# A change to a kernel

A Trainium2 kernel in raw Bass. Each change is traced through the code before it is run; then its result is given, and at the end why.

## The inputs

The reference program's inputs, by name, type and shape:

~~~text
x: float32 [1, 256, 256]
ctx_1024: float32 [1, 4096, 256]
mask_BxS2_bf1: bool [1, 4096]
L0_xattn_ln_x_g: float32 [256]
L0_xattn_ln_x_b: float32 [256]
L0_xattn_ln_l_g: float32 [256]
L0_xattn_ln_l_b: float32 [256]
L0_xattn_qn_g: float32 [64]
L0_xattn_kn_g: float32 [64]
L0_xattn_Wq: float32 [256, 1024]
L0_xattn_Wkv: float32 [256, 2048]
L0_xattn_Wout: float32 [1024, 256]
L0_xattn_bout: float32 [256]
L0_attn_Wq: float32 [256, 256]
L0_attn_bq: float32 [256]
L0_attn_Wk: float32 [256, 256]
L0_attn_bk: float32 [256]
L0_attn_Wv: float32 [256, 256]
L0_attn_bv: float32 [256]
L0_attn_Wo: float32 [256, 256]
L0_attn_bo: float32 [256]
L0_attn_Wfc: float32 [256, 256]
L0_attn_bfc: float32 [256]
L0_attn_proj: float32 [44, 16]
L0_ffn_Wg: float32 [256, 8]
L0_ffn_W1: float32 [8, 256, 1024]
L0_ffn_b1: float32 [8, 1024]
L0_ffn_W2: float32 [8, 1024, 256]
L0_ffn_b2: float32 [8, 256]
L0_ffn_Ws1: float32 [256, 1024]
L0_ffn_bs1: float32 [1024]
L0_ffn_Ws2: float32 [1024, 256]
L0_ffn_bs2: float32 [256]
~~~

## The kernel

This version passes the check below. Parts that the changes do not touch are left out, as marked.

~~~python
from contextlib import ExitStack
import concourse.bass as bass
from concourse import mybir
ALU = mybir.AluOpType
ACT = mybir.ActivationFunctionType
AX_X = mybir.AxisListType.X
F32 = mybir.dt.float32
F32R = mybir.dt.float32r
U32 = mybir.dt.uint32
P = 128
D = 256
KD = D // P
NQ = 256
QT = NQ // P
NCTX = 4096
CT = NCTX // P
NT = CT + QT
H = 16
DH = 64
INNER = H * DH
HQ = 4
NQUAD = H // HQ
QW = HQ * DH
NTILES = NQUAD * NT
GT = 4
NG = CT // GT
LN_EPS = 1e-5
RMS_FLOOR = 1e-8
# ... lines 29 to 40 left out
NORM_LINKS = 2
class Turn:
# ... lines 43 to 50 left out
    def slot(self):
        return self.c % self.per
    @property
    def lap(self):
        return self.c // self.per if self.i is None else self.i + self.c // self.per
def run(eng, body, first, end, per):
    turns = (end - first) // per
    if turns > 1:
        with eng.Fori(0, turns) as i:
            for c in range(per):
                body(Turn(first + c, per, i))
        first += turns * per
    for c in range(first, end):
        body(Turn(c, per))
def perceiver_kernel(nc, a, out, only_attention=False):
    xn_dram = nc.dram_tensor("xn_parts", (NT, P, KD * 2 * P), F32).ap()
    with ExitStack() as outer:
        def sem(name):
            return outer.enter_context(nc.semaphore(name))
        def keep(name, shape, dt=F32):
            return outer.enter_context(nc.sbuf_tensor(name, shape, dt))
        x_res = keep("x_res", [P, QT, D])
        ident = keep("ident", [P, P])
        ones = keep("ones", [P, P])
        neg_half = keep("neg_half", [P, QT * H])
        with ExitStack() as scope:
            def stay(name, shape, dt=F32):
                return scope.enter_context(nc.sbuf_tensor(name, shape, dt))
            attn_out = stay("attn_out", [P, NQUAD, HQ * NQ])
            weight_sum = stay("weight_sum", [P, NQUAD, HQ * NQ])
            with ExitStack() as inner:
                def hold(name, shape, dt=F32):
                    return inner.enter_context(nc.sbuf_tensor(name, shape, dt))
# ... lines 84 to 406 stand in the diff
            return [ctx.enter_context(nc.sbuf_tensor(f"{name}{b}", shape, dt)) for b in range(n)]
        xn = ring(4, "xn", [P, KD, 2, P], F32R)
        kv = ring(4, "kv", [P, 2 * HQ, 2, DH], F32R)
        k_sq = ring(2, "k_sq", [P, HQ, DH])
        k_ss = ring(4, "k_ss", [P, HQ])
        k_ms = ring(4, "k_ms", [P, HQ])
        k_rms = ring(4, "k_rms", [P, HQ])
        kt = ring(2, "kt", [P, HQ * P], F32R)
        probs = ring(2, "probs", [P, HQ * NQ])
        probs_hi = ring(2, "probs_hi", [P, HQ * NQ], F32R)
        probs_lo = ring(2, "probs_lo", [P, HQ * NQ], F32R)
        kv_ps = ctx.enter_context(nc.psum_tensor("kv_ps", [P, 2 * QW], F32))
        kt_ps = ctx.enter_context(nc.psum_tensor("kt_ps", [P, HQ * P], F32))
        s_ps = [ctx.enter_context(nc.psum_tensor(f"s_ps{b}", [P, HQ * NQ], F32)) for b in range(2)]
        o_ps = ctx.enter_context(nc.psum_tensor("o_ps", [P, HQ * NQ], F32))
        xn_in = [sem(f"xn_in{b}") for b in range(4)]
        kv_done, sq_done, kv_hi, kv_lo = sem("kv_done"), sem("sq_done"), sem("kv_hi"), sem("kv_lo")
        ss_done, ms_done, rms_done = sem("ss_done"), sem("ms_done"), sem("rms_done")
        kt_done, kt_kept, s_done, exp_done = sem("kt_done"), sem("kt_kept"), sem("s_done"), sem("exp_done")
        p_hi, p_lo, pv_done, sum_done, out_kept = sem("p_hi"), sem("p_lo"), sem("pv_done"), sem("sum_done"), sem("out_kept")
        block = ctx.enter_context(nc.Block())
        def steps(eng, step):
            for s in (-1, 0, 1, 2):
                step(Turn(s, 4), 0)
            for quad in range(NQUAD):
                first = quad * NT + 3
                with eng.Fori(0, 7) as i:
                    for c in range(4):
                        step(Turn(first + c, 4, i), quad)
# ... lines 436 to 439 left out
        def quad_of(t):
            return t.c // NT
        @block.sync
        def _(sp):
            def load(t, quad):
                if t.c >= 4:
                    sp.wait_ge(kv_done, t.n - 3)
                sp.dma_start(xn[t.slot][:].bitcast(F32).rearrange("p k s n -> p (k s n)"),
                             xn_dram[bass.ds((t + -quad * NT).n, 1)].rearrange("t p n -> p (t n)")).then_inc(xn_in[t.slot], 16)
            for quad in range(NQUAD):
                for c in range(4):
                    load(Turn(quad * NT + c, 4), quad)
                run(sp, lambda t: load(t, quad), quad * NT + 4, (quad + 1) * NT, 4)
        @block.tensor
        def _(pe):
            def project(t):
                quad = quad_of(t)
                pe.wait_ge(xn_in[t.slot], (t.lap + 1) * 16)
# ... lines 458 to 483 left out
            def scores(t):
                quad, b = quad_of(t), t.c % 2
# ... lines 486 to 498 left out
                    scores(s)
                if exists(s + -2):
                    weight_v(s + -2)
                if exists(s + 1):
                    transpose_k(s + 1)
            steps(pe, step)
        @block.scalar
# ... lines 506 to 521 stand in the diff
                act.wait_ge(kt_done, t.n + 1)
                if t.c >= 2:
                    act.wait_ge(s_done, t.n * 2 - 2)
                nc.scalar.activation(kt[t.c % 2][:], kt_ps[:], ACT.Copy).then_inc(kt_kept, 1)
            def squares_and_hi(t):
                act.wait_ge(kv_done, t.n + 1)
                if t.c >= 2:
                    act.wait_ge(ss_done, t.n - 1)
                nc.scalar.activation(k_sq[t.c % 2][:].rearrange("p h d -> p (h d)"), kv_ps[:, 0:QW], ACT.Square,
                                     scale=DH ** -0.5).then_inc(sq_done, 1)
                if t.c >= 4:
                    act.wait_ge(pv_done, t.n - 3)
                nc.scalar.activation(kv[t.slot][:, :, 0, :], kv_ps[:].rearrange("p (h d) -> p h d", d=DH), ACT.Copy).then_inc(kv_hi, 1)
# ... lines 535 to 543 left out
        def _(dve):
            def split_weights(t):
# ... lines 546 to 548 left out
                for c in range(2):
# ... lines 550 to 553 left out
                    nc.vector.tensor_tensor(probs_lo[b][:, two], probs[b][:, two], probs_hi[b][:, two].bitcast(F32),
                                            ALU.subtract).then_inc(p_lo, 1)
            def split_kv(t):
                dve.wait_ge(kv_hi, t.n + 1)
                nc.vector.tensor_tensor(kv[t.slot][:, :, 1, :], kv_ps[:].rearrange("p (h d) -> p h d", d=DH),
                                        kv[t.slot][:, :, 0, :].bitcast(F32), ALU.subtract).then_inc(kv_lo, 1)
                dve.wait_ge(sq_done, t.n + 1)
                if t.c >= 4:
                    dve.wait_ge(rms_done, t.n - 3)
                nc.vector.reduce_sum(k_ss[t.slot][:], k_sq[t.c % 2][:], AX_X).then_inc(ss_done, 1)
                dve.wait_ge(ss_done, t.n + 1)
                nc.vector.tensor_scalar_max(k_ms[t.slot][:], k_ss[t.slot][:], RMS_FLOOR ** 2).then_inc(ms_done, 1)
            def step(s, quad):
# ... lines 567 to 570 left out
                if exists(s + -2) and (s.c - 2) % NT == NT - 1:
                    dve.wait_ge(pv_done, s.c - 1)
                    nc.vector.tensor_copy(attn_out[:, (s.c - 2) // NT, :], o_ps[:]).then_inc(out_kept, 1)
            steps(dve, step)
        @block.gpsimd
        def _(pool):
            def sum_weights(t):
                pool.wait_ge(exp_done, t.n * 2 + 2)
                if t.c >= 1:
                    pool.wait_ge(sum_done, t.n)
                total = weight_sum[:, quad_of(t), :]
                nc.gpsimd.tensor_tensor(total, total, probs[t.c % 2][:], ALU.add).then_inc(sum_done, 1)
            def root(t):
                pool.wait_ge(ms_done, t.n + 1)
                if t.c >= 4:
                    pool.wait_ge(exp_done, t.n * 2 - 6)
                nc.gpsimd.tensor_tensor(k_rms[t.slot][:], k_ms[t.slot][:], neg_half[:, 0:HQ], ALU.pow).then_inc(rms_done, 1)
            def step(s, quad):
                if exists(s + -1):
                    sum_weights(s + -1)
                if exists(s + 1):
                    root(s + 1)
            steps(pool, step)
def attention_output(nc, sem, a, x_res, ones, attn_out, weight_sum):
    with ExitStack() as ctx:
        wout = ctx.enter_context(nc.sbuf_tensor("wout", [P, H, D], F32))
        bout = ctx.enter_context(nc.sbuf_tensor("bout", [P, D], F32))
# ... lines 598 to 601 left out
        sum_ready, inverse_done, scaled, y_done, own = sem("sum_ready"), sem("inverse_done"), sem("scaled"), sem("y_done"), sem("y_own")
        block = ctx.enter_context(nc.Block())
        @block.sync
        def _(sp):
            rows = a["L0_xattn_Wout"].rearrange("(h d) n -> d h n", d=DH)
            for c in range(2):
                sp.dma_start(wout[c * DH:(c + 1) * DH], rows).then_inc(wout_in, 16)
            sp.dma_start(bout[:], a["L0_xattn_bout"].partition_broadcast(P)).then_inc(bout_in, 16)
        @block.tensor
        def _(pe):
            for quad in range(NQUAD):
                if quad >= 2:
                    pe.wait_ge(inverse_done, quad - 1)
# ... lines 615 to 619 left out
            for h in range(H):
                if h % HQ == 0:
                    pe.wait_ge(scaled, h // HQ + 1)
                for j in range(QT):
                    at = (h % HQ) * NQ + j * P
# ... lines 625 to 628 left out
        def _(dve):
            for quad in range(NQUAD):
                dve.wait_ge(sum_ready, quad + 1)
                nc.vector.reciprocal(inverse[quad % 2][:], sum_ps[quad % 2][:]).then_inc(inverse_done, 1)
                dve.wait_ge(inverse_done, quad + 1)
                nc.vector.tensor_tensor(attn_out[:, quad, :], attn_out[:, quad, :], inverse[quad % 2][:], ALU.mult).then_inc(scaled, 1)
            dve.wait_ge(bout_in, 16)
            nc.vector.tensor_tensor(x_res[:], x_res[:], bout[:].unsqueeze(1).to_broadcast([P, QT, D]), ALU.add).then_inc(own, 1)
            dve.wait_ge(own, 1)
            dve.wait_ge(y_done, 1)
            nc.vector.tensor_tensor(x_res[:], x_res[:], y_ps[:, :, 0:D], ALU.add).then_inc(own, 1)
def row_norm(nc, dve, own, eps_done, root_done, src, dst, stats, mean_var, var_eps, rstd):
    for j in range(QT):
        last = nc.vector.bn_stats(stats[:, j, :], src[:, j, :])
# ... lines 643 to 645 left out
        last = nc.vector.bn_aggr(mean_var[:, j, :], stats[:, j, :])
# ... lines 647 to 651 left out
        last = nc.vector.tensor_scalar(dst[:, j, :], src[:, j, :], mean_var[:, j, 0:1], rstd[:, j:j + 1],
                                       ALU.subtract, ALU.mult)
# ... lines 654 to 657 left out
        def sb(name, shape, dt=F32):
            return ctx.enter_context(nc.sbuf_tensor("f_" + name, shape, dt))
# ... lines 660 to 662 left out
        stats, mean_var, var_eps, rstd = sb("stats", [P, QT, 6]), sb("mean_var", [P, QT, 2]), sb("var_eps", [P, QT]), sb("rstd", [P, QT])
# ... lines 664 to 680 left out
        w_in, bias_in, proj_in = sem("f_w_in"), sem("f_bias_in"), sem("f_proj_in")
        blocks_started, blocks_zeroed, blocks_half, blocks_done = (
            sem("f_blocks_started"), sem("f_blocks_zeroed"), sem("f_blocks_half"), sem("f_blocks_done"))
        own, eps_done, root_done, z_done, zt_done, zt_kept = (
            sem("f_own"), sem("f_eps_done"), sem("f_root_done"), sem("f_z_done"), sem("f_zt_done"), sem("f_zt_kept"))
# ... lines 686 to 692 left out
        block = ctx.enter_context(nc.Block())
        @block.sync
        def _(sp):
            for name, tile in w.items():
                sp.dma_start(tile[:], a["L0_attn_" + name].rearrange("(k p) n -> p k n", p=P)).then_inc(w_in, 16)
            with nc.allow_non_contiguous_dma(reason="a vector onto partitions"):
                for name, tile in columns.items():
                    sp.dma_start(tile[:], a["L0_attn_" + name].rearrange("(k p) -> p k", p=P)).then_inc(bias_in, 16)
            for name, tile in spread.items():
                sp.dma_start(tile[:], a["L0_attn_" + name].partition_broadcast(P)).then_inc(bias_in, 16)
            sp.wait_ge(blocks_zeroed, 1)
            for h in range(HH):
                sp.dma_start(proj_bd[DHP * h:DHP * (h + 1), h, :], a["L0_attn_proj"]).then_inc(proj_in, 16)
# ... lines 706 to 817 left out
            def link(ins):
                count[0] += 1
                ins.then_inc(own, 1)
                dve.wait_ge(own, count[0])
# ... lines 822 to 875 left out
        def sb(name, shape, dt=F32):
            return ctx.enter_context(nc.sbuf_tensor("e_" + name, shape, dt))
        def pair(name, shape, dt=F32):
            return [sb(f"{name}{b}", shape, dt) for b in range(2)]
# ... lines 880 to 884 left out
        stats, mean_var, var_eps, rstd = sb("stats", [P, QT, 6]), sb("mean_var", [P, QT, 2]), sb("var_eps", [P, QT]), sb("rstd", [P, QT])
# ... lines 886 to 905 left out
        own, eps_done, root_done, z_done, zt_done, zt_kept = (
            sem("e_own"), sem("e_eps_done"), sem("e_root_done"), sem("e_z_done"), sem("e_zt_done"), sem("e_zt_kept"))
        zp_done, logits_done, neg_done, gate_exp_done = sem("e_zp_done"), sem("e_logits_done"), sem("e_neg_done"), sem("e_gate_exp_done")
        share_done, share_t_done, share_t_kept, bias_done = (
            sem("e_share_done"), sem("e_share_t_done"), sem("e_share_t_kept"), sem("e_bias_done"))
# ... lines 911 to 913 left out
        block = ctx.enter_context(nc.Block())
# ... lines 915 to 930 left out
        def _(pool):
            nc.gpsimd.iota(number[:], [[1, E]], base=0, channel_multiplier=0).then_inc(numbered, 1)
            pool.wait_ge(eps_done, 1)
            nc.gpsimd.tensor_tensor(rstd[:], var_eps[:], neg_half[:, 0:QT], ALU.pow).then_inc(root_done, 1)
# ... lines 935 to 1021 left out
            def link(ins):
                count[0] += 1
                ins.then_inc(own, 1)
                dve.wait_ge(own, count[0])
# ... lines 1026 to 1096 left out
        block = ctx.enter_context(nc.Block())
        @block.sync
        def _(sp):
            sp.dma_start(out.rearrange("o (j p) d -> p (o j) d", p=P), x_res[:]).then_inc(stored, 16)
            sp.wait_ge(stored, 16)
# ... lines 1102 to 1119 left out
        own, shared = arrays.pop("L0_ffn_" + name), arrays.pop(f"L0_ffn_{name[0]}s{name[1]}")
        arrays["ffn_" + name] = np.concatenate([own, shared[None]])
    return arrays
~~~

## The check

Each version is built for the chip and then run in the instruction-level simulator with its race detector on. The run must end, and the outputs must be finite and agree with the reference within bounds. A version can fail by a data race, a semaphore race, a deadlock, NaN or inf, wrong values, a read of memory that it has not written, or a refusal by the build. The simulator fills memory that was never written with NaN and refuses most reads of bytes that still belong to an earlier tile.

## Change 1, to the kernel above

~~~diff
--- before.py
+++ after.py
@@ -84,323 +84,335 @@
                 wkv = hold("wkv", [P, NQUAD, KD, 2, 2 * QW], F32R)
                 q_parts = hold("q_parts", [P, H, 2, NQ], F32R)
                 score_bias = hold("score_bias", [P, NT])
-                queries(nc, sem, a, xn_dram, x_res, ident, ones, neg_half, q_parts, score_bias)
-                context(nc, sem, a, xn_dram, ident, neg_half, wkv, weight_sum)
+                prepare(nc, sem, a, xn_dram, x_res, ident, ones, neg_half, wkv, q_parts, score_bias, weight_sum)
                 attention(nc, sem, xn_dram, ident, neg_half, wkv, q_parts, score_bias, attn_out, weight_sum)
             attention_output(nc, sem, a, x_res, ones, attn_out, weight_sum)
         if not only_attention:
             performer(nc, sem, a, x_res, ident, neg_half)
             experts(nc, sem, a, x_res, ident, neg_half)
         store_result(nc, sem, out, x_res)
-def queries(nc, sem, a, xn_dram, x_res, ident, ones, neg_half, q_parts, score_bias):
+def prepare(nc, sem, a, xn_dram, x_res, ident, ones, neg_half, wkv, q_parts, score_bias, weight_sum):
+    groups = NG + 1
+    ctx_rows = a["ctx_1024"].rearrange("o (g j p) d -> g p (o j) d", p=P, j=GT)
     with ExitStack() as ctx:
         def sb(name, shape, dt=F32):
-            return ctx.enter_context(nc.sbuf_tensor(name, shape, dt))
-        stats = sb("q_stats", [P, 2, QT, 6])
-        mean_var = sb("q_mean_var", [P, 2, QT, 2])
-        var_eps = sb("q_var_eps", [P, 2, QT])
-        rstd = sb("q_rstd", [P, 2, QT])
-        z = sb("q_z", [P, 2, QT, D])
-        u = sb("q_u", [P, KD, QT, P])
-        parts = sb("q_xparts", [P, QT, KD, 2, P], F32R)
-        gains = sb("q_gains", [P, 2, KD])
+            return ctx.enter_context(nc.sbuf_tensor("p_" + name, shape, dt))
+        def ring(n, name, shape, dt=F32):
+            return [sb(f"{name}{b}", shape, dt) for b in range(n)]
+        rows = ring(3, "rows", [P, GT, D])
+        stats = ring(2, "stats", [P, GT, 6])
+        mean_var = ring(2, "mean_var", [P, GT, 2])
+        var_eps = ring(2, "var_eps", [P, GT])
+        rstd = ring(2, "rstd", [P, GT])
+        first_stats, first_mv = sb("first_stats", [P, QT, 6]), sb("first_mv", [P, QT, 2])
+        first_var, first_rstd = sb("first_var", [P, QT]), sb("first_rstd", [P, QT])
+        z = ring(2, "z", [P, GT, D])
+        u = ring(2, "u", [P, KD, GT, P])
+        parts = ring(2, "parts", [P, GT, KD, 2, P], F32R)
+        gains = sb("gains", [P, 2, 2, KD])
+        w_raw = ring(2, "w_raw", [P, KD, 2 * QW])
+        wq_raw = sb("wq_raw", [P, KD, INNER])
+        wq = sb("wq", [P, KD, 2, INNER], F32R)
         gq = sb("gq", [P, 2, DH])
         gqk = sb("gqk", [P, DH])
+        gq_col = sb("gq_col", [P, 2])
+        gqk_col = sb("gqk_col", [P, 1])
         bound = sb("bound", [P, DH + 2])
         mask_raw = sb("mask_raw", [P, CT], mybir.dt.uint8)
         mask_f = sb("mask_f", [P, CT])
-        wq_raw = sb("wq_raw", [P, KD, INNER])
-        wq = sb("wq", [P, KD, 2, INNER], F32R)
-        q_sq = sb("q_sq", [P, QT * H, DH])
-        q_ss = sb("q_ss", [P, QT * H])
-        q_rms = sb("q_rms", [P, QT * H])
-        qn = sb("qn", [P, QT * H, DH])
-        q_dup = sb("q_dup", [P, QT * H, 2, 2, DH])
-        xt_ps = ctx.enter_context(nc.psum_tensor("q_xt_ps", [P, KD, 512], F32))
-        q_ps = ctx.enter_context(nc.psum_tensor("q_ps", [P, QT * INNER], F32))
-        x_in, gains_in, gqk_in, mask_in, wq_in = sem("x_in"), sem("q_gains_in"), sem("gqk_in"), sem("mask_in"), sem("wq_in")
-        pool_const, ident_zeroed, ident_done = sem("pool_const"), sem("ident_zeroed"), sem("ident_done")
-        eps_done, root_done = sem("q_eps_done"), sem("q_root_done")
-        dve_own = sem("q_dve_own")
-        z_done, xt_done, u_done, parts_done, parts_out = (
-            sem("q_z_done"), sem("q_xt_done"), sem("q_u_done"), sem("q_parts_done"), sem("q_parts_out"))
-        wq_hi, wq_lo = sem("wq_hi"), sem("wq_lo")
-        q_done, sq_done, ss_done, rms_done = sem("q_done"), sem("q_sq_done"), sem("q_ss_done"), sem("q_rms_done")
-        dup_done, qt_done, qt_odd, qt_even = sem("q_dup_done"), sem("qt_done"), sem("qt_odd"), sem("qt_even")
+        q_sq = sb("q_sq", [P, H, DH])
+        q_ss, q_ms, q_rms = sb("q_ss", [P, QT, H]), sb("q_ms", [P, QT, H]), sb("q_rms", [P, QT, H])
+        qn = sb("qn", [P, QT, H, 2, DH])
+        zt_ps = [ctx.enter_context(nc.psum_tensor(f"p_zt_ps{b}", [P, KD, GT * P], F32)) for b in range(2)]
+        q_ps = ctx.enter_context(nc.psum_tensor("p_q_ps", [P, QT, INNER], F32))
+        x_in, gains_in, gq_in, mask_in, wq_in = sem("x_in"), sem("gains_in"), sem("gq_in"), sem("mask_in"), sem("wq_in")
+        rows_in, w_in = [sem(f"rows_in{b}") for b in range(3)], [sem(f"w_in{b}") for b in range(2)]
+        parts_out = [sem(f"parts_out{b}") for b in range(2)]
+        ident_zeroed, const_done, ident_done = sem("ident_zeroed"), sem("const_done"), sem("ident_done")
+        first_eps, first_root, first_done = sem("first_eps"), sem("first_root"), sem("first_done")
+        own, stats_done, aggr_done, eps_done, root_done = (
+            sem("p_own"), sem("stats_done"), sem("aggr_done"), sem("eps_done"), sem("root_done"))
+        z_done, zt_done, u_done, hi_done, lo_done = sem("z_done"), sem("zt_done"), sem("u_done"), sem("hi_done"), sem("lo_done")
+        w_hi, w_lo, wq_hi, wq_lo = sem("w_hi"), sem("w_lo"), sem("wq_hi"), sem("wq_lo")
+        q_done, q_sq_done, q_ss_done, q_ms_done, q_rms_done, qn_done = (
+            sem("q_done"), sem("q_sq_done"), sem("q_ss_done"), sem("q_ms_done"), sem("q_rms_done"), sem("qn_done"))
+        qt_done, qt_hi, qt_lo, col_done = sem("qt_done"), sem("qt_hi"), sem("qt_lo"), sem("col_done")
+        def tiles_of(n):
+            return QT if n == 0 else GT
         block = ctx.enter_context(nc.Block())
         @block.sync
         def _(sp):
             sp.dma_start(x_res[:], a["x"].rearrange("o (j p) d -> p (o j) d", p=P)).then_inc(x_in, 16)
-            sp.dma_start(wq_raw[:], a["L0_xattn_Wq"].rearrange("(k p) n -> p k n", p=P)).then_inc(wq_in, 16)
-            sp.wait_ge(parts_done, 1)
-            sp.dma_start(xn_dram[CT:NT, :, :].rearrange("t p n -> p t n"),
-                         parts[:].bitcast(F32).rearrange("p t k s n -> p t (k s n)")).then_inc(parts_out, 16)
-            sp.wait_ge(parts_out, 16)
+            sp.dma_start(rows[1][:], ctx_rows[0]).then_inc(rows_in[1], 16)
+            sp.dma_start(rows[2][:], ctx_rows[1]).then_inc(rows_in[2], 16)
+            sp.dma_start(rows[0][:], ctx_rows[2]).then_inc(rows_in[0], 16)
+            for n in range(groups):
+                if n >= 1 and n + 3 < groups:
+                    sp.wait_ge(z_done, n + 1)
+                    sp.dma_start(rows[n % 3][:], ctx_rows[n + 2]).then_inc(rows_in[n % 3], 16)
+                t, first = tiles_of(n), CT if n == 0 else (n - 1) * GT
+                sp.wait_ge(lo_done, n + 1)
+                sp.dma_start(xn_dram[first:first + t, :, :].rearrange("t p n -> p t n"),
+                             parts[n % 2][:, 0:t].bitcast(F32).rearrange("p t k s n -> p t (k s n)")).then_inc(parts_out[n % 2], 16)
+            for b in range(2):
+                sp.wait_ge(parts_out[b], 16 * len(range(b, groups, 2)))
         @block.gpsimd
         def _(pool):
             nc.gpsimd.memset(ident[:], 0.0).then_inc(ident_zeroed, 1)
-            nc.gpsimd.memset(neg_half[:], -0.5).then_inc(pool_const, 1)
-            nc.gpsimd.memset(ones[:], 1.0).then_inc(pool_const, 1)
+            nc.gpsimd.memset(neg_half[:], -0.5).then_inc(const_done, 1)
+            nc.gpsimd.memset(ones[:], 1.0).then_inc(const_done, 1)
             pool.wait_ge(ident_zeroed, 1)
             nc.gpsimd.affine_select(out=ident[:], in_=ident[:], compare_op=ALU.not_equal, fill=1.0,
                                     base=0, pattern=[[-1, P]], channel_multiplier=1).then_inc(ident_done, 1)
-            pool.wait_ge(pool_const, 2)
-            for n in range(2):
+            pool.wait_ge(const_done, 2)
+            pool.wait_ge(first_eps, 1)
+            nc.gpsimd.tensor_tensor(first_rstd[:], first_var[:], neg_half[:, 0:QT], ALU.pow).then_inc(first_root, 1)
+            def root(n):
+                t = tiles_of(n)
                 pool.wait_ge(eps_done, n + 1)
-                nc.gpsimd.tensor_tensor(rstd[:, n, :], var_eps[:, n, :], neg_half[:, 0:QT], ALU.pow).then_inc(root_done, 1)
-            pool.wait_ge(ss_done, 1)
-            nc.gpsimd.tensor_tensor(q_rms[:], q_ss[:], neg_half[:], ALU.pow).then_inc(rms_done, 1)
+                nc.gpsimd.tensor_tensor(rstd[n % 2][:, 0:t], var_eps[n % 2][:, 0:t], neg_half[:, 0:t], ALU.pow).then_inc(root_done, 1)
+            def weights_lo(quad):
+                pool.wait_ge(w_hi, quad + 1)
+                nc.gpsimd.tensor_tensor(wkv[:, quad, :, 1, :], w_raw[quad % 2][:], wkv[:, quad, :, 0, :].bitcast(F32),
+                                        ALU.subtract).then_inc(w_lo, 1)
+            for n in range(5):
+                root(n)
+            for j in range(QT):
+                pool.wait_ge(q_ms_done, j + 1)
+                nc.gpsimd.tensor_tensor(q_rms[:, j, :], q_ms[:, j, :], neg_half[:, 0:H], ALU.pow).then_inc(q_rms_done, 1)
+                root(5 + j)
+            for n in range(7, groups):
+                root(n)
+                weights_lo(n - 7)
+            for quad in range(groups - 7, NQUAD):
+                weights_lo(quad)
         @block.scalar
         def _(act):
+            act.dma_start(wq_raw[:], a["L0_xattn_Wq"].rearrange("(k p) n -> p k n", p=P)).then_inc(wq_in, 16)
             with nc.allow_non_contiguous_dma(reason="a vector onto partitions"):
-                for n, name in enumerate(("ln_l_g", "ln_l_b")):
-                    act.dma_start(gains[:, n, :], a["L0_xattn_" + name].rearrange("(k p) -> p k", p=P)).then_inc(gains_in, 16)
-            for n, name in enumerate(("qn_g", "kn_g")):
-                act.dma_start(gq[:, n, :], a["L0_xattn_" + name].partition_broadcast(P)).then_inc(gqk_in, 16)
+                for n, name in enumerate(("ln_l_g", "ln_l_b", "ln_x_g", "ln_x_b")):
+                    act.dma_start(gains[:, n // 2, n % 2, :], a["L0_xattn_" + name].rearrange("(k p) -> p k", p=P)).then_inc(gains_in, 16)
+                for n, name in enumerate(("qn_g", "kn_g")):
+                    act.dma_start(gq[:, n, :], a["L0_xattn_" + name].partition_broadcast(P)).then_inc(gq_in, 16)
+                    for c in range(2):
+                        act.dma_start(gq_col[c * DH:(c + 1) * DH, n:n + 1], a["L0_xattn_" + name].rearrange("(p o) -> p o", o=1)).then_inc(gq_in, 16)
             act.dma_start(mask_raw[:], a["mask_BxS2_bf1"]).then_inc(mask_in, 16)
+            w_view = a["L0_xattn_Wkv"].rearrange("(k p) (s q n) -> q s p k n", p=P, s=2, q=NQUAD)
+            def load_weights(quad):
+                for s in range(2):
+                    act.dma_start(w_raw[quad % 2][:, :, s * QW:(s + 1) * QW], w_view[quad, s]).then_inc(w_in[quad % 2], 16)
+            load_weights(0)
+            load_weights(1)
+            def affine_and_hi(n):
+                t, which = tiles_of(n), 0 if n == 0 else 1
+                act.wait_ge(zt_done, n + 1)
+                if n >= 2:
+                    act.wait_ge(lo_done, n - 1)
+                for k in range(KD):
+                    last = nc.scalar.activation(u[n % 2][:, k, 0:t].rearrange("p t n -> p (t n)"), zt_ps[n % 2][:, k, 0:t * P],
+                                                ACT.Identity, scale=gains[:, which, 0, k:k + 1], bias=gains[:, which, 1, k:k + 1])
+                last.then_inc(u_done, 1)
+                act.wait_ge(u_done, n + 1)
+                if n >= 2:
+                    act.wait_ge(parts_out[n % 2], 16 * (n // 2))
+                for k in range(KD):
+                    last = nc.scalar.activation(parts[n % 2][:, 0:t, k, 0, :], u[n % 2][:, k, 0:t], ACT.Copy)
+                last.then_inc(hi_done, 1)
+            def squares(j):
+                act.wait_ge(q_done, j + 1)
+                if j:
+                    act.wait_ge(q_ss_done, j)
+                nc.scalar.activation(q_sq[:].rearrange("p h d -> p (h d)"), q_ps[:, j, :], ACT.Square,
+                                     scale=DH ** -0.5).then_inc(q_sq_done, 1)
+            def weights_hi(quad):
+                act.wait_ge(w_in[quad % 2], 32 * (quad // 2 + 1))
+                nc.scalar.activation(wkv[:, quad, :, 0, :], w_raw[quad % 2][:], ACT.Copy).then_inc(w_hi, 1)
+            def keep_qt(c):
+                act.wait_ge(qt_done, c + 1)
+                nc.scalar.activation(q_parts[:, 4 * c:4 * c + 4, 0, :], q_ps[:, c % 2, :].rearrange("p (h q) -> p h q", h=4),
+                                     ACT.Copy, scale=gqk_col[:]).then_inc(qt_hi, 1)
             act.wait_ge(wq_in, 16)
             nc.scalar.activation(wq[:, :, 0, :], wq_raw[:], ACT.Copy).then_inc(wq_hi, 1)
-            act.wait_ge(gains_in, 32)
-            act.wait_ge(xt_done, 1)
-            for k in range(KD):
-                last = nc.scalar.activation(u[:, k], xt_ps[:, k, 0:QT * P], ACT.Identity,
-                                            scale=gains[:, 0, k:k + 1], bias=gains[:, 1, k:k + 1])
-            last.then_inc(u_done, 1)
-            act.wait_ge(q_done, 1)
-            nc.scalar.activation(q_sq[:].rearrange("p h d -> p (h d)"), q_ps[:], ACT.Square,
-                                 scale=DH ** -0.5).then_inc(sq_done, 1)
-            for n in range(1, H // 2, 2):
-                act.wait_ge(qt_done, n + 1)
-                nc.scalar.activation(q_parts[:, 2 * n:2 * n + 2].rearrange("p h s q -> p (h s q)"),
-                                     q_ps[:, 1024:2048], ACT.Copy).then_inc(qt_odd, 1)
+            act.wait_ge(gains_in, 64)
+            affine_and_hi(0)
+            affine_and_hi(1)
+            weights_hi(0)
+            affine_and_hi(2)
+            squares(0)
+            affine_and_hi(3)
+            squares(1)
+            affine_and_hi(4)
+            weights_hi(1)
+            affine_and_hi(5)
+            affine_and_hi(6)
+            act.wait_ge(col_done, 1)
+            keep_qt(0)
+            affine_and_hi(7)
+            keep_qt(1)
+            keep_qt(2)
+            affine_and_hi(8)
+            keep_qt(3)
+            for quad in range(2, NQUAD):
+                act.wait_ge(w_lo, quad - 1)
+                load_weights(quad)
+            for quad in range(2, NQUAD):
+                weights_hi(quad)
         @block.vector
         def _(dve):
             count = [0]
             def link(ins):
                 count[0] += 1
-                ins.then_inc(dve_own, 1)
-                dve.wait_ge(dve_own, count[0])
-            def norm(n, src):
-                for j in range(QT):
-                    link(nc.vector.bn_stats(stats[:, n, j, :], src[:, j, :]))
-                    link(nc.vector.bn_aggr(mean_var[:, n, j, :], stats[:, n, j, :]))
-                nc.vector.tensor_scalar_add(var_eps[:, n, :], mean_var[:, n, :, 1], LN_EPS).then_inc(eps_done, 1)
+                ins.then_inc(own, 1)
+                dve.wait_ge(own, count[0])
+            def statistics(n, src):
+                b, t = n % 2, tiles_of(n)
+                for j in range(t):
+                    last = nc.vector.bn_stats(stats[b][:, j, :], src[:, j, :])
+                last.then_inc(stats_done, 1)
+                dve.wait_ge(stats_done, n + 1)
+                for j in range(t):
+                    last = nc.vector.bn_aggr(mean_var[b][:, j, :], stats[b][:, j, :])
+                last.then_inc(aggr_done, 1)
+                dve.wait_ge(aggr_done, n + 1)
+                nc.vector.tensor_scalar_add(var_eps[b][:, 0:t], mean_var[b][:, 0:t, 1], LN_EPS).then_inc(eps_done, 1)
+            def normalise(n, src):
+                b = n % 2
                 dve.wait_ge(root_done, n + 1)
-                for j in range(QT):
-                    last = nc.vector.tensor_scalar(z[:, n, j, :], src[:, j, :], mean_var[:, n, j, 0:1],
-                                                   rstd[:, n, j:j + 1], ALU.subtract, ALU.mult)
-                return last
+                if n >= 2:
+                    dve.wait_ge(zt_done, n - 1)
+                for j in range(tiles_of(n)):
+                    last = nc.vector.tensor_scalar(z[b][:, j, :], src[:, j, :], mean_var[b][:, j, 0:1],
+                                                   rstd[b][:, j:j + 1], ALU.subtract, ALU.mult)
+                last.then_inc(z_done, 1)
+            def lo(n):
+                b, t = n % 2, tiles_of(n)
+                dve.wait_ge(hi_done, n + 1)
+                for k in range(KD):
+                    last = nc.vector.tensor_tensor(parts[b][:, 0:t, k, 1, :], u[b][:, k, 0:t], parts[b][:, 0:t, k, 0, :].bitcast(F32), ALU.subtract)
+                last.then_inc(lo_done, 1)
+            def arrived(n):
+                dve.wait_ge(rows_in[n % 3], 16 * (n // 3 + (0 if n % 3 == 0 else 1)))
+                return rows[n % 3]
+            def mean_squares(j):
+                dve.wait_ge(q_sq_done, j + 1)
+                nc.vector.reduce_sum(q_ss[:, j, :], q_sq[:], AX_X).then_inc(q_ss_done, 1)
+                dve.wait_ge(q_ss_done, j + 1)
+                nc.vector.tensor_scalar_max(q_ms[:, j, :], q_ss[:, j, :], RMS_FLOOR ** 2).then_inc(q_ms_done, 1)
+            def scale_queries(j):
+                dve.wait_ge(q_rms_done, j + 1)
+                heads = [P, H, DH]
+                for c in range(2):
+                    last = nc.vector.tensor_tensor(qn[:, j, :, c, :], q_ps[:, j, :].rearrange("p (h d) -> p h d", d=DH),
+                                                   q_rms[:, j, :].unsqueeze(2).to_broadcast(heads), ALU.mult)
+                last.then_inc(qn_done, 1)
+            def qt_lo_part(c):
+                dve.wait_ge(qt_hi, c + 1)
+                nc.vector.scalar_tensor_tensor(q_parts[:, 4 * c:4 * c + 4, 1, :], q_ps[:, c % 2, :].rearrange("p (h q) -> p h q", h=4),
+                                               gqk_col[:], q_parts[:, 4 * c:4 * c + 4, 0, :].bitcast(F32),
+                                               ALU.mult, ALU.subtract).then_inc(qt_lo, 1)
             dve.wait_ge(x_in, 16)
-            link(norm(0, x_res))
-            norm(1, z[:, 0]).then_inc(z_done, 1)
-            dve.wait_ge(gqk_in, 32)
+            for j in range(QT):
+                link(nc.vector.bn_stats(first_stats[:, j, :], x_res[:, j, :]))
+                link(nc.vector.bn_aggr(first_mv[:, j, :], first_stats[:, j, :]))
+            nc.vector.tensor_scalar_add(first_var[:], first_mv[:, :, 1], LN_EPS).then_inc(first_eps, 1)
+            dve.wait_ge(first_root, 1)
+            for j in range(QT):
+                link(nc.vector.tensor_scalar(z[1][:, j, :], x_res[:, j, :], first_mv[:, j, 0:1],
+                                             first_rstd[:, j:j + 1], ALU.subtract, ALU.mult))
+            statistics(0, z[1])
+            statistics(1, arrived(1))
+            normalise(0, z[1])
+            link(nc.vector.memset(score_bias[:, CT:NT], 0.0))
+            normalise(1, rows[1])
+            dve.wait_ge(wq_hi, 1)
+            nc.vector.tensor_tensor(wq[:, :, 1, :], wq_raw[:], wq[:, :, 0, :].bitcast(F32), ALU.subtract).then_inc(wq_lo, 1)
+            lo(0)
+            statistics(2, arrived(2))
+            lo(1)
+            normalise(2, rows[2])
+            dve.wait_ge(gq_in, 16 * 6)
+            nc.vector.scalar_tensor_tensor(gqk_col[:], gq_col[:, 0:1], DH ** -0.5, gq_col[:, 1:2], ALU.mult, ALU.mult).then_inc(col_done, 1)
             link(nc.vector.scalar_tensor_tensor(gqk[:], gq[:, 0, :], DH ** -0.5, gq[:, 1, :], ALU.mult, ALU.mult))
+            statistics(3, arrived(3))
             link(nc.vector.scalar_tensor_tensor(bound[:, 0:DH], gqk[:], -1.0, gqk[:], ALU.mult, ALU.max))
+            lo(2)
+            normalise(3, rows[0])
+            mean_squares(0)
+            statistics(4, arrived(4))
+            lo(3)
+            mean_squares(1)
+            normalise(4, rows[1])
             link(nc.vector.reduce_max(bound[:, DH:DH + 1], bound[:, 0:DH], AX_X))
+            statistics(5, arrived(5))
+            scale_queries(0)
+            lo(4)
+            scale_queries(1)
+            normalise(5, rows[2])
             link(nc.vector.tensor_scalar(bound[:, DH + 1:DH + 2], bound[:, DH:DH + 1], float(DH), -EXP_ROOM, ALU.mult, ALU.add))
+            statistics(6, arrived(6))
             link(nc.vector.tensor_scalar(bound[:, DH:DH + 1], bound[:, DH + 1:DH + 2], 0.0, -1.0, ALU.max, ALU.mult))
+            lo(5)
+            normalise(6, rows[0])
             dve.wait_ge(mask_in, 16)
             link(nc.vector.tensor_copy(mask_f[:], mask_raw[:]))
-            link(nc.vector.memset(score_bias[:, CT:NT], 0.0))
+            statistics(7, arrived(7))
             link(nc.vector.tensor_scalar(score_bias[:, 0:CT], mask_f[:], 1e30, -1e30, ALU.mult, ALU.add))
+            lo(6)
+            qt_lo_part(0)
+            normalise(7, rows[1])
             link(nc.vector.tensor_scalar(score_bias[:], score_bias[:], bound[:, DH:DH + 1], None, ALU.add))
-            dve.wait_ge(wq_hi, 1)
-            nc.vector.tensor_tensor(wq[:, :, 1, :], wq_raw[:], wq[:, :, 0, :].bitcast(F32), ALU.subtract).then_inc(wq_lo, 1)
-            dve.wait_ge(u_done, 1)
-            for k in range(KD):
-                link(nc.vector.tensor_copy(parts[:, :, k, 0, :], u[:, k]))
-                last = nc.vector.tensor_tensor(parts[:, :, k, 1, :], u[:, k], parts[:, :, k, 0, :].bitcast(F32), ALU.subtract)
-            last.then_inc(parts_done, 1)
-            dve.wait_ge(sq_done, 1)
-            link(nc.vector.reduce_sum(q_ss[:], q_sq[:], AX_X))
-            nc.vector.tensor_scalar_max(q_ss[:], q_ss[:], RMS_FLOOR ** 2).then_inc(ss_done, 1)
-            dve.wait_ge(rms_done, 1)
-            heads = [P, QT * H, DH]
-            link(nc.vector.tensor_tensor(qn[:], q_ps[:].rearrange("p (h d) -> p h d", d=DH),
-                                         q_rms[:].unsqueeze(2).to_broadcast(heads), ALU.mult))
-            link(nc.vector.tensor_tensor(qn[:], qn[:], gqk[:].unsqueeze(1).to_broadcast(heads), ALU.mult))
-            for c in range(2):
-                link(nc.vector.tensor_copy(q_dup[:, :, 0, c, :].bitcast(F32R), qn[:]))
-            for c in range(2):
-                last = nc.vector.tensor_tensor(q_dup[:, :, 1, c, :].bitcast(F32R), qn[:], q_dup[:, :, 0, c, :], ALU.subtract)
-            last.then_inc(dup_done, 1)
-            for n in range(0, H // 2, 2):
-                dve.wait_ge(qt_done, n + 1)
-                nc.vector.tensor_copy(q_parts[:, 2 * n:2 * n + 2].rearrange("p h s q -> p (h s q)"),
-                                      q_ps[:, 0:1024]).then_inc(qt_even, 1)
+            statistics(8, arrived(8))
+            lo(7)
+            qt_lo_part(1)
+            normalise(8, rows[2])
+            qt_lo_part(2)
+            nc.vector.memset(weight_sum[:], 0.0)
+            lo(8)
+            qt_lo_part(3)
         @block.tensor
         def _(pe):
+            def transposes(n):
+                pe.wait_ge(z_done, n + 1)
+                if n >= 2:
+                    pe.wait_ge(u_done, n - 1)
+                for k in range(KD):
+                    for j in range(tiles_of(n)):
+                        last = nc.tensor.transpose(zt_ps[n % 2][:, k, j * P:(j + 1) * P],
+                                                   z[n % 2][:, j, k * P:(k + 1) * P], ident[:])
+                last.then_inc(zt_done, 1)
             pe.wait_ge(ident_done, 1)
-            pe.wait_ge(z_done, 1)
-            for k in range(KD):
-                for j in range(QT):
-                    last = nc.tensor.transpose(xt_ps[:, k, j * P:(j + 1) * P], z[:, 1, j, k * P:(k + 1) * P], ident[:])
-            last.then_inc(xt_done, 1)
-            pe.wait_ge(parts_done, 1)
+            transposes(0)
+            transposes(1)
+            pe.wait_ge(lo_done, 1)
             pe.wait_ge(wq_lo, 1)
             for j in range(QT):
                 for c in range(INNER // 512):
-                    last = part_products(nc, q_ps[:, j * INNER + c * 512:j * INNER + (c + 1) * 512],
-                                         lambda k, s: parts[:, j, k, s, :],
+                    last = part_products(nc, q_ps[:, j, c * 512:(c + 1) * 512],
+                                         lambda k, s: parts[0][:, j, k, s, :],
                                          lambda k, s: wq[:, k, s, c * 512:(c + 1) * 512])
-            last.then_inc(q_done, 1)
-            pe.wait_ge(dup_done, 1)
-            for n in range(H // 2):
-                if n >= 2:
-                    pe.wait_ge(qt_odd if n % 2 else qt_even, n // 2)
-                for h in range(2):
-                    for s in range(2):
-                        for j in range(QT):
-                            at = (n % 2) * 1024 + h * 512 + s * NQ + j * P
-                            last = nc.tensor.transpose(q_ps[:, at:at + P],
-                                                       q_dup[:, j * H + 2 * n + h, s].rearrange("p c d -> p (c d)"), ident[:])
+                last.then_inc(q_done, 1)
+            for n in range(2, 7):
+                transposes(n)
+            def transpose_queries(c):
+                if c >= 2:
+                    pe.wait_ge(qt_lo, c - 1)
+                for h in range(4):
+                    for j in range(QT):
+                        at = h * NQ + j * P
+                        last = nc.tensor.transpose(q_ps[:, c % 2, at:at + P], qn[:, j, 4 * c + h].rearrange("p c d -> p (c d)"), ident[:])
                 last.then_inc(qt_done, 1)
+            pe.wait_ge(qn_done, QT)
+            transpose_queries(0)
+            transpose_queries(1)
+            transposes(7)
+            transpose_queries(2)
+            transposes(8)
+            transpose_queries(3)
 def part_products(nc, out, stationary, moving, kd=KD):
     terms = [(k, s, m) for k in range(kd) for s, m in ((0, 0), (0, 1), (1, 0))]
     for n, (k, s, m) in enumerate(terms):
         last = nc.tensor.matmul(out, stationary(k, s), moving(k, m), start=n == 0, stop=n == len(terms) - 1)
     return last
-def context(nc, sem, a, xn_dram, ident, neg_half, wkv, weight_sum):
-    ctx_rows = a["ctx_1024"].rearrange("o (g j p) d -> g p (o j) d", p=P, j=GT)
-    with ExitStack() as ctx:
-        def pair(name, shape, dt=F32):
-            return [ctx.enter_context(nc.sbuf_tensor(f"{name}{b}", shape, dt)) for b in range(2)]
-        rows = pair("c_rows", [P, GT, D])
-        stats = pair("c_stats", [P, GT, 6])
-        mean_var = pair("c_mean_var", [P, GT, 2])
-        var_eps = pair("c_var_eps", [P, GT])
-        rstd = pair("c_rstd", [P, GT])
-        z = pair("c_z", [P, GT, D])
-        u = pair("c_u", [P, KD, GT, P])
-        parts = pair("c_parts", [P, GT, KD, 2, P], F32R)
-        gains = ctx.enter_context(nc.sbuf_tensor("c_gains", [P, 2, KD], F32))
-        w_raw = ctx.enter_context(nc.sbuf_tensor("wkv_raw", [P, NQUAD, KD, 2 * QW], F32))
-        zt_ps = [ctx.enter_context(nc.psum_tensor(f"c_zt_ps{b}", [P, KD, GT * P], F32)) for b in range(2)]
-        rows_in = [sem(f"c_rows_in{b}") for b in range(2)]
-        parts_out = [sem(f"c_parts_out{b}") for b in range(2)]
-        gains_in, w_in = sem("c_gains_in"), sem("wkv_in")
-        stats_done, aggr_done, eps_done, root_done = sem("c_stats_done"), sem("c_aggr_done"), sem("c_eps_done"), sem("c_root_done")
-        z_done, zt_done, u_done, hi_done, lo_done = (
-            sem("c_z_done"), sem("c_zt_done"), sem("c_u_done"), sem("c_hi_done"), sem("c_lo_done"))
-        w_hi, w_lo = sem("wkv_hi"), sem("wkv_lo")
-        block = ctx.enter_context(nc.Block())
-        @block.sync
-        def _(sp):
-            with nc.allow_non_contiguous_dma(reason="a vector onto partitions"):
-                for n, name in enumerate(("ln_x_g", "ln_x_b")):
-                    sp.dma_start(gains[:, n, :], a["L0_xattn_" + name].rearrange("(k p) -> p k", p=P)).then_inc(gains_in, 16)
-            for b in range(2):
-                sp.dma_start(rows[b][:], ctx_rows[b]).then_inc(rows_in[b], 16)
-            def store(t):
-                sp.wait_ge(lo_done, t.n + 1)
-                sp.dma_start(xn_dram[bass.ds(t.n * GT, GT), :, :].rearrange("t p n -> p t n"),
-                             parts[t.slot][:].bitcast(F32).rearrange("p t k s n -> p t (k s n)")).then_inc(parts_out[t.slot], 16)
-            def store_and_load(t):
-                store(t)
-                sp.dma_start(rows[t.slot][:], ctx_rows[bass.ds(t.n + 2, 1)].rearrange("g p j d -> p (g j) d")).then_inc(rows_in[t.slot], 16)
-            run(sp, store_and_load, 0, NG - 2, 2)
-            run(sp, store, NG - 2, NG, 2)
-            for b in range(2):
-                sp.wait_ge(parts_out[b], 16 * (NG // 2))
-        @block.gpsimd
-        def _(pool):
-            def root(t):
-                pool.wait_ge(eps_done, t.n + 1)
-                nc.gpsimd.tensor_tensor(rstd[t.slot][:], var_eps[t.slot][:], neg_half[:, 0:GT], ALU.pow).then_inc(root_done, 1)
-            run(pool, root, 0, NG, 2)
-        @block.scalar
-        def _(act):
-            w_view = a["L0_xattn_Wkv"].rearrange("(k p) (s q n) -> q s p k n", p=P, s=2, q=NQUAD)
-            for quad in range(NQUAD):
-                for s in range(2):
-                    act.dma_start(w_raw[:, quad, :, s * QW:(s + 1) * QW], w_view[quad, s]).then_inc(w_in, 16)
-            def affine(t):
-                act.wait_ge(zt_done, t.n + 1)
-                if t.c >= 2:
-                    act.wait_ge(lo_done, t.n - 1)
-                for k in range(KD):
-                    last = nc.scalar.activation(u[t.slot][:, k].rearrange("p t n -> p (t n)"), zt_ps[t.slot][:, k, :], ACT.Identity,
-                                                scale=gains[:, 0, k:k + 1], bias=gains[:, 1, k:k + 1])
-                last.then_inc(u_done, 1)
-            act.wait_ge(gains_in, 32)
-            run(act, affine, 0, 2, 2)
-            act.wait_ge(w_in, 16 * 2 * NQUAD)
-            for quad in range(NQUAD):
-                nc.scalar.activation(wkv[:, quad, :, 0, :], w_raw[:, quad], ACT.Copy).then_inc(w_hi, 1)
-            run(act, affine, 2, NG, 2)
-        @block.vector
-        def _(dve):
-            def statistics(t):
-                b = t.slot
-                dve.wait_ge(rows_in[b], (t.lap + 1) * 16)
-                for j in range(GT):
-                    last = nc.vector.bn_stats(stats[b][:, j, :], rows[b][:, j, :])
-                last.then_inc(stats_done, 1)
-            def variance(t):
-                b = t.slot
-                for j in range(GT):
-                    last = nc.vector.bn_aggr(mean_var[b][:, j, :], stats[b][:, j, :])
-                last.then_inc(aggr_done, 1)
-                dve.wait_ge(aggr_done, t.n + 1)
-                nc.vector.tensor_scalar_add(var_eps[b][:], mean_var[b][:, :, 1], LN_EPS).then_inc(eps_done, 1)
-            def normalise(t):
-                b = t.slot
-                dve.wait_ge(root_done, t.n + 1)
-                if t.c >= 2:
-                    dve.wait_ge(zt_done, t.n - 1)
-                for j in range(GT):
-                    last = nc.vector.tensor_scalar(z[b][:, j, :], rows[b][:, j, :], mean_var[b][:, j, 0:1],
-                                                   rstd[b][:, j:j + 1], ALU.subtract, ALU.mult)
-                last.then_inc(z_done, 1)
-            def split_hi(t, more):
-                b = t.slot
-                dve.wait_ge(u_done, t.n + 1)
-                if more:
-                    dve.wait_ge(stats_done, t.n + 2)
-                if t.c >= 2:
-                    dve.wait_ge(parts_out[b], t.lap * 16)
-                for k in range(KD):
-                    last = nc.vector.tensor_copy(parts[b][:, :, k, 0, :], u[b][:, k])
-                last.then_inc(hi_done, 1)
-            def split_lo(t):
-                b = t.slot
-                dve.wait_ge(hi_done, t.n + 1)
-                for k in range(KD):
-                    last = nc.vector.tensor_tensor(parts[b][:, :, k, 1, :], u[b][:, k], parts[b][:, :, k, 0, :].bitcast(F32), ALU.subtract)
-                last.then_inc(lo_done, 1)
-            def next_two(t):
-                statistics(t + 1)
-                split_hi(t, True)
-                variance(t + 1)
-                split_lo(t)
-                normalise(t + 1)
-            nc.vector.memset(weight_sum[:], 0.0)
-            statistics(Turn(0, 2))
-            dve.wait_ge(stats_done, 1)
-            variance(Turn(0, 2))
-            normalise(Turn(0, 2))
-            run(dve, next_two, 0, 2, 2)
-            for quad in range(NQUAD):
-                dve.wait_ge(w_hi, quad + 1)
-                nc.vector.tensor_tensor(wkv[:, quad, :, 1, :], w_raw[:, quad], wkv[:, quad, :, 0, :].bitcast(F32),
-                                        ALU.subtract).then_inc(w_lo, 1)
-            run(dve, next_two, 2, NG - 2, 2)
-            next_two(Turn(NG - 2, 2))
-            split_hi(Turn(NG - 1, 2), False)
-            split_lo(Turn(NG - 1, 2))
-        @block.tensor
-        def _(pe):
-            def transposes(t):
-                pe.wait_ge(z_done, t.n + 1)
-                if t.c >= 2:
-                    pe.wait_ge(u_done, t.n - 1)
-                for k in range(KD):
-                    for j in range(GT):
-                        last = nc.tensor.transpose(zt_ps[t.slot][:, k, j * P:(j + 1) * P],
-                                                   z[t.slot][:, j, k * P:(k + 1) * P], ident[:])
-                last.then_inc(zt_done, 1)
-            run(pe, transposes, 0, 2, 2)
-            run(pe, transposes, 2, NG, 2)
 def attention(nc, sem, xn_dram, ident, neg_half, wkv, q_parts, score_bias, attn_out, weight_sum):
     with ExitStack() as ctx:
         def ring(n, name, shape, dt=F32):
@@ -506,16 +518,16 @@
         def _(act):
             def weights(t):
                 b = t.c % 2
-                local = (t + -quad_of(t) * NT).n
+                key_tile = t + -quad_of(t) * NT
                 act.wait_ge(rms_done, t.n + 1)
                 if t.c >= 2:
                     act.wait_ge(p_lo, t.n * 2 - 2)
                     act.wait_ge(sum_done, t.n - 1)
                 for h in range(HQ):
-                    if h % 2 == 0:
+                    if h == 0:
                         act.wait_ge(s_done, t.n * 2 + (1 + h // 2))
                     last = nc.scalar.activation(probs[b][:, h * NQ:(h + 1) * NQ], s_ps[b][:, h * NQ:(h + 1) * NQ], ACT.Exp,
-                                                scale=k_rms[t.slot][:, h:h + 1], bias=score_bias[:, bass.ds(local, 1)])
+                                                scale=k_rms[t.slot][:, h:h + 1], bias=score_bias[:, bass.ds(key_tile.n, 1)])
                     if h % 2:
                         last.then_inc(exp_done, 1)
             def keep_kt(t):
~~~

### Trace

1. The diff, hunk by hunk.
 - The caller replaces `queries` and `context` with one `prepare`.
 - `prepare` buffers: three `rows` slots, two-slot rings for `stats`, `mean_var`, `var_eps`, `rstd`, `z`, `u`, `parts` and `w_raw`, then `wq_raw`, `wq`, `q_sq`, `qn` and `gqk_col`. PSUM holds `zt_ps` twice and `q_ps`.
 - `prepare` engines: SP loads and stores nine groups. Pool runs `root` and `weights_lo`. ACT runs `affine_and_hi`, `squares`, `weights_hi` and `keep_qt`. DVE and PE follow unrolled orders.
 - `context` is deleted with its semaphores.
 - `attention.weights`: `local` becomes `key_tile`, and the guard of the `s_done` wait goes from `h % 2 == 0` to `h == 0`.

2. Space. The kept buffers take 3200 + 32768 (`attn_out`, `weight_sum`) + 65536 (`wkv`, `q_parts`) + 136 = 101640 bytes. The large `prepare` buffers are rows 12288, z 8192, u 8192, parts 16384, w_raw 8192, wq_raw 8192, wq 16384, q_sq 4096 and qn 16384, which is 98304, plus about 2 KB of small ones. The total is near 202000 bytes against about 212992 usable. PSUM is 2 × 4096 + 8192 = 16384, exactly the eight banks.

3. Row slots. Does a reload overwrite a live group? Group n uses slot n % 3. Slots 1, 2, 0 are filled first. At n=1, `sp.wait_ge(z_done, n + 1)` waits for 2 and loads group 4 into slot 1. At n=5 it waits for 6 and loads group 8 into slot 2. `arrived(4)` waits for 32, `arrived(6)` for 32 on slot 0, and `arrived(8)` for 48. One load per semaphore is in flight at a time, so an early count from another DMA cannot fill the wait.

4. `z[1]` carries the first norm. `normalise(0, z[1])` reads it and `normalise(1, rows[1])` overwrites it. The linked memset of `score_bias[:, CT:NT]` stands between them and waits for its own completion on strict-FIFO DVE. The first norm's dependent reads are linked too.

5. `parts[0]` is read by the store of group 0 and by the q projection. Can `affine_and_hi(2)` overwrite it too early? It waits for `zt_done` 3, which PE posts after the projection because it issues `transposes(2)` afterwards and matmuls complete in program order. It also waits for `parts_out[0]` 16. Group 8 waits for 64, the stores of groups 0, 2, 4 and 6. `u[0]` is covered by `lo_done` n-1.

6. `q_ps`. `squares(0)` reads half 0 while PE fills half 1, which are different banks. `transpose_queries(0)` waits for `qn_done` 2, which follows `mean_squares(1)` and so both `squares`. Query transposes 2 and 3 wait for `qt_lo` 1 and 2, and each `qt_lo_part` follows `qt_hi`, so ACT and DVE do not meet in a bank. `scalar_tensor_tensor` takes one tensor from PSUM and one from SBUF, which is legal. `gqk_col` is ready through `col_done`, and its DMAs through 96 = 16 × 6.

7. Deadlock, walked by hand.
 - First trips: DVE `lo(0)` needs ACT `affine_and_hi(0)`, which needs `zt_done` 1 and has it from PE's `transposes(0)`, after `normalise(0)`. PE then needs `lo_done` 1 and `wq_lo` 1, both before DVE waits on group 2.
 - Middle: `scale_queries(0)` needs `q_rms_done` 1 and Pool has passed five roots by then. `normalise(5)` needs `root_done` 6, which follows the first q root and `eps_done` 6.
 - Late: `lo(7)` needs `affine_and_hi(7)` after `keep_qt(0)`. PE issues `transpose_queries(0)` and `(1)` without a wait between them, and `transposes(7)` then waits for `normalise(7)`, which follows `qt_lo_part(0)`. `normalise(8)` needs `root(8)` after `weights_lo(0)`, whose `w_hi` 1 is long there.
 - Last: `transpose_queries(3)` needs `qt_lo` 2, posted before `normalise(8)`. ACT then reloads both `w_raw` slots after `w_lo` 1 and 2, waits for 64 on each slot's `w_in`, and Pool finishes quads 2 and 3. No cycle appears.

8. Stores. The last SP waits are 80 for slot 0 (five groups) and 64 for slot 1 (four). `xn_dram` has therefore landed before `attention` reads it.

9. `key_tile` is a Turn and `key_tile.n` is used in `bass.ds`, the same expression as before. Index 0 to 33 stays in `score_bias`.

10. The guard. `weights` now waits once, at h=0, for `t.n * 2 + (1 + h // 2)`. For t=0 that is `s_done` 1; previously h=2 also waited for 2. For t=5 it is 11, where 12 was also required. `keep_kt` uses `t.n * 2 - 2` as "scores of t-2 finished", so the count is two per key tile. Value 1 stands for heads 0 and 1 only. `s_ps[b]` has 1024 fp32 columns: heads 0 and 1 lie in its first 2 KiB bank, heads 2 and 3 in its second. The exps for h=2 and h=3 read `s_ps[b][:, 512:1024]`, which PE may still be writing.

11. Does another wait cover that second half? `rms_done` t+1 comes from Pool's root of the key norm, before the scores. `p_lo` 2t-2 and `sum_done` t-1 concern tile t-2. The h=0 and h=1 exps give elapsed time but no order. `kv_done` of t+1, through `squares_and_hi`, tracks the projection rather than the scores. One wait could cover it: `kt_done` t+2 in `keep_kt(t + 1)`, as PE issues `transpose_k(s + 1)` after `scores(s)`. That needs ACT to run `keep_kt(s + 1)` before `weights(s)`, and ACT's step order is in the lines left out. It would also have made the removed second wait redundant in the passing code, together with the split at h=0 and h=2 that lets exps start on the first half. The printed lines of `weights` themselves give no edge.

12. Consequence. PE writing and ScalarE reading one bank and quadrant at the same time is a collision by the Trainium skill's PSUM page, and without overlap it is still an unordered read after write. Stale or unwritten scores might also reach the outputs, but the unordered pair is what the race detector meets first.

13. Weighing. `prepare` closes on slots, banks, counts and progress. Its riskiest access, the overwrite of `parts[0]`, is closed by `act.wait_ge(zt_done, n + 1)` against the q projection and by the wait for `parts_out[0]` against the store. The lost wait for `s_done` 2t+2 leaves the exps of heads 2 and 3 unordered with the second-half score matmuls, starting at key tile 0. The forecast is a data race on `s_ps`; the remaining doubt is the unseen ACT step order.

Verdict before the run: it fails with a data race (chance of passing: 8 in 100).

### Result

The version failed with a data race.

~~~text
PsumBankConflict: PSUM bank conflict (core 0): Activation READ(s_ps0) and the earlier PE WRITE(s_ps0) both use PSUM bank 3, partitions 0-31, and nothing orders them: the earlier instruction is PE instruction #148 and engine Activation is only synchronized with PE instructions through #144.
Prior Instruction I-923 :  PE Matmult out=[dt.float32@s_ps0_set+768:[[1024, 128], [1, 256]]] in=[dt.float32r@q_parts_set+1792:[[8192, 128], [1, 256]], dt.float32r@kt0_set+384:[[512, 128], [1, 128]]] start_tensor_calc=False stop_tensor_calc=True tile_size=(128, 128) tile_position=(0, 0)  update:S[s_done]++1
Current Instruction I-2464 : ACT Activation out=[dt.float32@probs0_set+512:[[1024, 128], [1, 256]]] in=[dt.float32@s_ps0_set+512:[[1024, 128], [1, 256]], dt.float32@score_bias_set:[[34, 128], [1, 1]], dt.float32@k_rms0_set+2:[[4, 128], [1, 1]], 0] func=ActivationFunctionType.Exp 
~~~

## Trying a fix

Steps 10 and 11 found this fault. PE #148, the matmul that writes s_ps0 from column 768 and posts s_done, belongs to heads 2 and 3; Activation is synchronized only through #144, and the read from column 512 is the h=2 exp. The guard h == 0 dropped its wait for 2t+2; restoring h % 2 == 0 supplies it.

~~~diff
--- before.py
+++ after.py
@@ -525,5 +525,5 @@
                     act.wait_ge(sum_done, t.n - 1)
                 for h in range(HQ):
-                    if h == 0:
+                    if h % 2 == 0:
                         act.wait_ge(s_done, t.n * 2 + (1 + h // 2))
                     last = nc.scalar.activation(probs[b][:, h * NQ:(h + 1) * NQ], s_ps[b][:, h * NQ:(h + 1) * NQ], ACT.Exp,
~~~

With the guard back, the h=2 exp waits for s_done 2t+2, which the second-half matmul posts, so the exps of heads 2 and 3 come after the write. The wait is the one of the passing kernel and adds no cycle, count or space. What remains is prepare: a race or deadlock there might still show, but the run already got past it into attention, and steps 3 to 8 closed its slots and counts. Chance of passing: 88 in 100.

The patched version passed the check.

The pass confirms that the missing wait was the fault and that `prepare` and `key_tile` pass beside it; no run tested either alone, and the patched version was not run on a chip. The patch cures the fault and gives up only the narrowed guard. Waiting for 2t+2 already at h=0 would also order the reads, but hold back the first half's exps. "belongs to heads 2 and 3": a write from column 768 is head 3 alone.

## Why change 1 failed

Two engines that touch one PSUM bank in the same 32-partition quadrant must be ordered, even where their byte ranges differ; the Trainium skill's PSUM page states the rule. Before the change, the second wait of each key tile, ahead of the exps of its upper half, gave these lines that order.

A chip would be exposed too: the page has such an overlap raise `PSUM_COLLISION`, mostly with wrong data for the reader. Whether the two would overlap in time on a chip was not run.

The trace in hindsight. The forecast was right. Step 10 decided it. Step 11 checked the other waits and rested in part on the left-out ACT step order, since `kt_done` t+2 might have covered the read. The result settles that doubt: nothing covered it at the reported read. The start at key tile 0 in step 13 is likely, as `s_ps0` and `k_rms0` fit it, but they fit every fourth tile as well. The patched version leaves `prepare` untouched and passes, which fits its closings in steps 2 to 8 for the simulator.

To carry over. When a change narrows the guard of a semaphore wait inside an unrolled loop, list the value that each trip used to wait for and the PSUM bank that it reads. Where a dropped value ordered the read after another engine's access to that bank and quadrant, something else must give that order, even where the byte ranges differ.
